# A change to a kernel

A Trainium2 kernel in Tile for eight cores. Each change is traced through the code before it is run; then its result is given, and at the end why.

## The inputs

From the reference program:

~~~python
kernel_name = 'mk_adaln_d1_jaxref_r4_1663d6'
~~~

The reference program's inputs, by name, type and shape, before any split over the cores:

~~~text
L0_attn_hidden_states: bfloat16 [2, 2048, 512]
L0_attn_in_proj_w: bfloat16 [2048, 512]
L0_attn_conv_w: bfloat16 [1024, 1, 4]
L0_attn_conv_b: bfloat16 [1024]
L0_attn_x_proj_w: bfloat16 [160, 1024]
L0_attn_dt_proj_w: bfloat16 [1024, 128]
L0_attn_dt_proj_b: bfloat16 [1024]
L0_attn_A_log: bfloat16 [1024, 16]
L0_attn_D: bfloat16 [1024]
L0_attn_out_proj_w: bfloat16 [512, 1024]
L0_ffn_factors: bfloat16 [8, 512, 512]
L0_ffn_bias: bfloat16 [512]
L0_c: bfloat16 [2, 512]
L0_wmod: bfloat16 [512, 3072]
~~~

## The kernel

This version passes the check below. Parts that the changes do not touch are left out, as marked.

~~~python
from contextlib import ExitStack
import numpy as np
import concourse.bass as bass
from concourse import mybir
BF = mybir.dt.bfloat16
F32 = mybir.dt.float32
AF = mybir.ActivationFunctionType
ALU = mybir.AluOpType
GROUPS = [list(range(8))]
W8 = ("core_a", "core_b", "hbm")
P = 128
NST = 16
EPS = 1e-5
NCH = 4
TC = 512
# ... lines 16 to 29 left out
def kernel(tc, ins, outs):
# ... lines 31 to 39 left out
    with ExitStack() as es:
        const = es.enter_context(tc.sbuf_pool(name="const", bufs=1))
        work = es.enter_context(tc.sbuf_pool(name="work", bufs=2))
        small = es.enter_context(tc.sbuf_pool(name="small", bufs=4))
        bcp = es.enter_context(tc.sbuf_pool(name="bcp", bufs=2))
        scp = es.enter_context(tc.sbuf_pool(name="scp", bufs=3))
        psm = es.enter_context(tc.psum_pool(name="psm", bufs=3))
        psb = es.enter_context(tc.psum_pool(name="psb", bufs=2))
        psy = es.enter_context(tc.psum_pool(name="psy", bufs=1))
# ... lines 49 to 51 left out
        def exchange(dst, src, **word):
            while open_colls:
                yield
            open_colls.append(1)
            ncoll[0] += 1
            with tc.collective(replica_groups=GROUPS, shared_outs=[dst], sems=1, stream=f"x{ncoll[0] % 4}") as cc:
                yield
                (recv,) = cc.sems
                inc = cc.remote_dma_broadcast_einops(dst, src, remote_sem=recv, **word)
                cc.wait_inc(recv, inc, acquire=[dst])
            open_colls.pop()
            yield
        def gather(dst, src, pat="R p f -> S p R f"):
            return exchange(dst, src, repeat=pat)
        def a2a(dst, src, pat="R p S f -> S p R f"):
            return exchange(dst, src, rearrange=pat)
        def run(g):
            for _ in g:
                pass
# ... lines 71 to 73 left out
        nc.scalar.activation(warm[:], zero1[:], AF.Silu)
        pid = nc.sync.partition_id()
        q = pid % 4
        identf = const.tile([P, P], F32, name="identf")
# ... lines 78 to 85 stand in the diff
            for par in range(2):
                nc.sync.dma_start(
# ... lines 88 to 93 stand in the diff
        x4 = x[0].rearrange("(c t) h -> c t h", c=NCH)
        t0 = (q * P + 509) % 512
        nc.sync.dma_start(out=xh[0:3, :], in_=x4[0, bass.ds(t0, 3), :])
# ... lines 97 to 111 stand in the diff
        nc.sync.dma_start(out=dtb[:], in_=ins["L0_attn_dt_proj_b"][:].rearrange("(p o) -> p o", o=1))
        alog = const.tile([P, NST], BF, name="alog")
# ... lines 114 to 121 stand in the diff
        nc.sync.dma_start(out=biasr[:], in_=ins["L0_ffn_bias"][:].rearrange("(o e) -> o e", o=1))
        epst = const.tile([P, 1], F32, name="epst")
        nc.gpsimd.memset(epst[:], EPS)
        nhalf = const.tile([P, 1], F32, name="nhalf")
        nc.gpsimd.memset(nhalf[:], -0.5)
        ident = const.tile([P, P], BF, name="ident")
        nc.vector.tensor_copy(ident[:], identf[:])
# ... lines 129 to 134 stand in the diff
            mvt = small.tile([P, 2], F32, name="mvt")
            nc.vector.bn_aggr(mvt[:rows], st[:rows])
            rs = small.tile([P, 1], F32, name="rs")
            if on_pool:
                ve = small.tile([P, 1], F32, name="ve")
                nc.gpsimd.tensor_tensor(out=ve[:rows], in0=mvt[:rows, 1:2], in1=epst[:rows], op=ALU.add)
                nc.gpsimd.tensor_tensor(out=rs[:rows], in0=ve[:rows], in1=nhalf[:rows], op=ALU.pow)
            else:
                lv = small.tile([P, 1], F32, name="ve")
                nc.scalar.activation(lv[:rows], mvt[:rows, 1:2], AF.Ln, bias=epst[:rows])
                nc.scalar.activation(rs[:rows], lv[:rows], AF.Exp, scale=-0.5)
            return mvt, rs
# ... lines 147 to 208 stand in the diff
                nc.vector.tensor_scalar(out=cdiag[:, i, :], in0=ident[:], scalar1=convwf[:, i:i + 1], scalar2=None, op0=ALU.mult)
            else:
# ... lines 211 to 216 stand in the diff
        m = const.tile([P, 24], F32, name="m")
# ... lines 218 to 243 stand in the diff
            return ap.rearrange("p t (j two) -> p t two j", two=2)
        def par_out(ap):
            return ap.rearrange("p t (two j) -> p t two j", two=2)
        def inproj(chs, e, ):
            nt = len(chs)
            pp = psm.tile([P, nt, w], F32, name="ph", tag="mm")
            for k in range(4):
                nc.tensor.matmul(pp[:], lhsT=WT[0][:, e, k * P:(k + 1) * P], rhs=hTs[chs][:, k, :, :], start=(k == 0), stop=(k == 3))
            return pp
        def evac_h(chs, e, pp, dve):
            hp = work.tile([P, len(chs), w], BF, name=f"hp{len(chs)}", bufs=3)
            if dve:
                nc.vector.tensor_copy(hp[:], pp[:])
            else:
                nc.scalar.activation(hp[:], pp[:], AF.Copy)
            return hp
        def conv(chs, e, hp, pool_, tag):
            pc = pool_.tile([P, len(chs), P], F32, name="pc", tag=tag)
            for t in range(4):
                nc.tensor.matmul(pc[:], lhsT=cdiag[:, e * 4 + t, :], rhs=hp[:, :, t:t + P], start=(t == 0), stop=(t == 3))
            return pc
        def evac_u(u, e, pc, silu):
            nc.scalar.activation(par_out(u[:, e]), deint(pc[:]), AF.Silu if silu else AF.Identity, bias=cbt[:, e:e + 1])
        def gate(chs, e):
            pp = psm.tile([P, len(chs), P], F32, name="pg", tag="mm")
            for k in range(4):
                nc.tensor.matmul(pp[:], lhsT=WT[1][:, e, k * P:(k + 1) * P], rhs=hTs[chs][:, k, :, 3:w], start=(k == 0), stop=(k == 3))
            return pp
# ... lines 272 to 278 stand in the diff
            return t[:].rearrange("p r t f -> p r (t f)")
        def xproj(chs, u):
            nt = len(chs)
            dl = work.tile([P, nt * P], BF, name="dl", bufs=1)
            bc = work.tile([32, nt * P], BF, name="bc", bufs=1)
            pd = psm.tile([P, nt, P], F32, name="pd", tag="mm")
            for e in range(8):
                nc.tensor.matmul(pd[:], lhsT=XPT[:, e, 0:P], rhs=u[:, e], start=(e == 0), stop=(e == 7))
            pb = psm.tile([32, nt, P], F32, name="pb", tag="mm")
            for e in range(8):
# ... lines 289 to 295 stand in the diff
            DLt = recv_tile(nt, f"DL{chs[0]}")
            yield from gather(fl(DLt), dl[:])
            BCd = nc.dram_tensor(f"BC{chs[0]}", [32, nt * 2, 8, 64], BF)
            yield from gather(BCd[:, :, :, :], bc[:].rearrange("p (t j) -> p t j", j=64), "R p t j -> S p t R j")
            for t, c in enumerate(chs):
                DL[c] = DLt[:, :, t, :]
                BC[c] = BCd[:, 2 * t:2 * t + 2, :, :].rearrange("n t r j -> n t (r j)")
        def send_u(chs, u):
            Ut = recv_tile(len(chs), f"U{chs[0]}")
            yield from a2a(fl(Ut), fl(u))
            for t, c in enumerate(chs):
                UA[c] = Ut[:, :, t, :]
        def send_g(chs, gt):
            Gt = recv_tile(len(chs), f"G{chs[0]}")
# ... lines 310 to 348 stand in the diff
        nc.tensor.transpose(tp[:], dtw[:], ident[:])
        dtwt = const.tile([P, P], BF, name="dtwt")
        nc.vector.tensor_copy(dtwt[:], tp[:])
        dtbf = const.tile([P, 1], F32, name="dtbf")
        nc.vector.tensor_copy(dtbf[:], dtb[:])
# ... lines 354 to 356 left out
        nc.vector.tensor_scalar(out=ddiag[:], in0=ident[:], scalar1=dvf[:], scalar2=None, op0=ALU.mult)
        nc.vector.tensor_scalar(out=aneg[:], in0=aneg[:], scalar1=-1.0, scalar2=None, op0=ALU.mult)
        def pview(ap):
            return ap.rearrange("p r (t j) -> p t r j", t=2)
        chunk = [dict() for _ in range(NCH)]
        def prep(c):
            d = chunk[c]
            U = pview(UA[c])
# ... lines 365 to 382 stand in the diff
            yield
            nc.vector.tensor_tensor(out=dt[:], in0=dt[:], in1=e1[:], op=ALU.add)
            dts = work.tile([P, TC], F32, name="dts")
            nc.vector.tensor_tensor(out=dts[:], in0=dt[:, 0, :], in1=dt[:, 1, :], op=ALU.add)
            dtu = work.tile([P, 2, TC], BF, name="dtu")
            nc.vector.tensor_tensor(out=dtu[:].rearrange("p t (r j) -> p t r j", j=64), in0=dt[:].rearrange("p t (r j) -> p t r j", j=64), in1=U, op=ALU.mult)
            d.update(dt=dt, dts=dts, dtu=dtu, U=U)
            yield
        def prep_q0(c):
            d = chunk[c]
            bs = small.tile([16, TC], BF, name="bs", bufs=1)
            nc.sync.dma_start(out=bs[:], in_=BC[c][0:16, 0, :])
            cs = small.tile([16, TC], BF, name="cs", bufs=1)
            nc.sync.dma_start(out=cs[:], in_=BC[c][16:32, 0, :])
            yield
            bcm = small.tile([16, TC], BF, name="bcm", bufs=1)
            nc.vector.tensor_tensor(out=bcm[:], in0=bs[:], in1=cs[:], op=ALU.mult)
            pq = psm.tile([P, TC], F32, name="pq", tag="mm")
            nc.tensor.matmul(pq[:], lhsT=onesb[:], rhs=bcm[:], start=True, stop=True)
            yield
            q0 = work.tile([P, TC], BF, name="q0")
# ... lines 404 to 414 stand in the diff
                normalize(xr[c][:], P, xn[:, t, :], sts[t])
            yield
            hT = hTs[chs]
            prev = None
            for k in range(5):
                cur = None
                if k < 4:
                    cur = psm.tile([P, nt, P], BF, name="tph", tag="mm")
                    for t in range(nt):
# ... lines 424 to 432 stand in the diff
            pps, hps, pcs = {}, {}, {}
# ... lines 434 to 467 stand in the diff
                cur = gate(gchs, e) if e < 8 else None
                if e > 0:
                    evac_g(gt, e - 1, prev, False)
                prev = cur
                yield
        def gates(gchs):
            gt = send_tile(len(gchs), f"g{gchs[0]}")
            yield from gate_raw(gchs, gt)
            f = gt[:].rearrange("p e t f -> p (e t f)")
            nc.scalar.activation(f, f, AF.Silu)
            yield
            yield from send_g(gchs, gt)
        wts = {}
        def out_prep():
            tp = psm.tile([P, 512], BF, name="tpo", tag="mm")
# ... lines 483 to 503 stand in the diff
                    nc.scalar.activation(dg[:], identf[:], AF.Copy, scale=gv[:, k:k + 1])
                    nc.tensor.matmul(rp[:, k * P:(k + 1) * P], lhsT=ones[:], rhs=dg[:], start=True, stop=True)
                yield
# ... lines 507 to 526 stand in the diff
            yield
            nc.sync.dma_start(out=WF, in_=WFd[:, :, :].rearrange("(k t) p e -> (t p) k e", t=2))
            yield
            br = const.tile([1, 512], BF, name="br")
            nc.vector.tensor_tensor(out=br[:], in0=biasr[:], in1=row[0:1, :], op=ALU.mult)
            for k in range(4):
                nc.gpsimd.tensor_tensor(out=WF[:, k, :], in0=WF[:, k, :], in1=row[:], op=ALU.mult)
                yield
# ... lines 535 to 541 stand in the diff
            nc.tensor.matmul(po[:], lhsT=ident[:], rhs=xr[c][:], start=True, stop=False)
            for e in range(8):
                nc.tensor.matmul(po[:], lhsT=YR[:, e, :], rhs=wts["WO"][:, e, :], start=False, stop=(e == 7))
            yield
            mvt, rs = ln_stats(po[:], P, True)
            yield
# ... lines 548 to 557 stand in the diff
            yield
            for k in range(4):
                nc.scalar.activation(h2[:, k, :], tp[:, k, :], AF.Identity, scale=cb1[:, k:k + 1], bias=sb[:, k:k + 1])
            yield
            nc.tensor.matmul(po[:], lhsT=onesb[0:1, :], rhs=wts["br"][:], start=False, stop=False, skip_group_check=True)
# ... lines 563 to 569 stand in the diff
            yield
            for b in range(2):
                for par in range(2):
                    nc.sync.dma_start(
# ... lines 574 to 580 stand in the diff
            if 2 * k < NG:
                c, n = divmod(2 * k, NST)
                Bts[k] = bcp.tile([P, 2, 2, TC], BF, name="Bt", tag="Bt")
                nc.sync.dma_start(out=Bts[k][:], in_=BC[c][n:n + 2].partition_broadcast(P))
        def load_c(k):
            if 2 * k < NG:
                c, n = divmod(2 * k, NST)
                Cts[k] = bcp.tile([P, 2, 2, TC], BF, name="Ct", tag="Ct")
                nc.sync.dma_start(out=Cts[k][:], in_=BC[c][16 + n:18 + n].partition_broadcast(P))
        def exps(g):
# ... lines 591 to 593 left out
            d = chunk[c]
            a01 = scp.tile([P, 2, TC], BF, name="a01", bufs=4)
            nc.scalar.activation(a01[:], d["dt"][:], AF.Exp, scale=aneg[:, n:n + 1])
            a2 = scp.tile([P, TC], F32, name="a2")
            nc.scalar.activation(a2[:], d["dts"][:], AF.Exp, scale=aneg[:, n:n + 1])
            As[g] = (a01, a2)
        def input_b(g):
# ... lines 601 to 603 left out
            b = scp.tile([P, 2, TC], BF, name="b")
            nc.vector.tensor_tensor(out=b[:], in0=chunk[c]["dtu"][:], in1=Bts[g // 2][:, g % 2], op=ALU.mult)
            Bs[g] = b
        def input_p(g):
# ... lines 608 to 610 left out
            pr = scp.tile([P, TC], BF, name="pr", bufs=2)
            nc.vector.tensor_tensor(out=pr[:], in0=As[g][0][:, 1, :], in1=b[:, 0, :], op=ALU.mult)
            pb2 = psb.tile([P, TC], F32, name="pb2")
            nc.tensor.matmul(pb2[:], lhsT=ident[:], rhs=b[:, 1, :], start=True, stop=False)
            nc.tensor.matmul(pb2[:], lhsT=ident[:], rhs=pr[:], start=False, stop=True)
            Bs[g] = pb2
        def scan(g):
            c, n = divmod(g, NST)
            s = S[n // 4]
            a2 = As[g][1]
            pb2 = Bs.pop(g)
            for bb in range(2):
                sl = slice(bb * H, (bb + 1) * H)
                nc.vector.tensor_tensor_scan(out=s[:, n % 4, bb, 1:H + 1], data0=a2[:, sl], data1=pb2[:, sl],
                                             initial=s[:, n % 4, bb, 0:1], op0=ALU.mult, op1=ALU.add)
        def outputs(g):
            c, n = divmod(g, NST)
            s = S[n // 4]
            a01 = As.pop(g)[0]
            z = scp.tile([P, 2, TC], BF, name="z", bufs=4)
            Ct = Cts[g // 2]
            nc.gpsimd.tensor_tensor(out=z[:, 1, :].rearrange("p (b h) -> p b h", b=2), in0=s[:, n % 4, :, 1:H + 1],
                                    in1=Ct[:, g % 2, 1, :].rearrange("p (b h) -> p b h", b=2), op=ALU.mult)
            w_ = scp.tile([P, 2, H], BF, name="w")
            nc.vector.tensor_tensor(out=w_[:], in0=a01[:, 0, :].rearrange("p (b h) -> p b h", b=2), in1=s[:, n % 4, :, 0:H], op=ALU.mult)
            nc.gpsimd.tensor_tensor(out=z[:, 0, :], in0=w_[:].rearrange("p b h -> p (b h)"), in1=Ct[:, g % 2, 0, :], op=ALU.mult)
            if n % 4 == 3 and c < NCH - 1:
                nc.gpsimd.tensor_copy(s[:, :, :, 0:1], s[:, :, :, H:H + 1])
            Zs[g] = z
        def accumulate(g):
# ... lines 641 to 643 left out
            d = chunk[c]
            if n == 0:
                yps[c] = psy.tile([P, 2, TC], F32, name="yp")
                for par in range(2):
                    nc.tensor.matmul(yps[c][:, par, :], lhsT=ddiag[:], rhs=d["U"][:, par], start=True, stop=False)
                nc.tensor.matmul(yps[c][:, 0, :], lhsT=ident[:], rhs=d["q0"][:], start=False, stop=False)
            z = Zs.pop(g)
# ... lines 651 to 675 stand in the diff
        load_b(1)
        load_c(1)
        exps(0)
# ... lines 679 to 681 left out
        for g in range(NG):
            for start, rate, make in TASKS:
                if start == g:
                    tasks.append((rate, make()))
# ... lines 686 to 697 left out
            for t in list(tasks):
                for _ in range(t[0]):
                    if next(t[1], "end") == "end":
                        tasks.remove(t)
                        break
        for t in tasks:
            run(t[1])
        for g in range(NG - LAG, NG):
            accumulate(g)
        finish_y(NCH - 1)
        run(out_phase(NCH - 1))
~~~

## The check

Each version is built for the chip and then run in the instruction-level simulator with its race detector on. The run must end, and the outputs must be finite and agree with the reference within bounds. A version can fail by a data race, a semaphore race, a deadlock, NaN or inf, wrong values, a read of memory that it has not written, or a refusal by the build. The simulator fills memory that was never written with NaN and refuses most reads of bytes that still belong to an earlier tile. Tile gives a tile its slot at its first write; tiles of one tag take their slots in the order in which the code first writes them, while other ready work may be reordered; a deadlock over slots is found when the kernel is built. The race detector takes semaphore waits and drains, with what follows from them, as order. Queue order serves between TensorE's matmuls and transposes, except in the row-tile case below; on another engine it does not order a compute instruction's write after an earlier compute instruction's read, whatever the distance. It also counts as data races, when nothing orders them, two engines on one PSUM bank and 32-partition quadrant, reads included; two matmuls from different row tiles of one tiling mode into one bank and quadrant; and two Pool instructions in which different Q7 cores both read or both write the same 16 partitions, the cores being counted from each operand's start partition. A wait on an engine's compute instruction covers its earlier compute instructions. Most reads of SBUF or PSUM bytes last written under another tensor's name are refused, padding included.

## Change 1, to the kernel above

~~~diff
--- before.py
+++ after.py
@@ -78,8 +78,6 @@
         nc.scalar.dma_start(out=identf[:], in_=ident_dram[:, :])
         cmod = const.tile([8, P], BF, name="cmod")
         nc.scalar.dma_start(out=cmod[:], in_=ins["L0_c"][:, :].rearrange("b (k p) -> (b k) p", p=P))
-        wmod = bcp.tile([P, 4, 384], BF, name="wmod", tag="Ct")
-        nc.scalar.dma_start(out=wmod[:], in_=ins["L0_wmod"][:, :].rearrange("(k p) n -> p k n", p=P))
         win = bcp.tile([P, 2, 512], BF, name="win", tag="Bt")
         xr = [const.tile([P, 512], BF, name=f"xr{c}") for c in range(NCH)]
         def load_x(c):
@@ -88,6 +86,8 @@
                     out=xr[c][par * 64:par * 64 + 64, :],
                     in_=x[0, bass.ds(q * P + c * TC, P), :].rearrange("(j two) h -> two j h", two=2)[par])
         nc.sync.dma_start(out=win[:, 0, :], in_=ins["L0_attn_in_proj_w"][bass.ds(pid * P, P), :])
+        wmod = bcp.tile([P, 4, 384], BF, name="wmod", tag="Ct")
+        nc.sync.dma_start(out=wmod[:], in_=ins["L0_wmod"][:, :].rearrange("(k p) n -> p k n", p=P))
         load_x(0)
         xh = const.tile([P, 512], BF, name="xh")
         nc.vector.memset(xh[:], 0.0)
@@ -97,15 +97,16 @@
         nc.sync.dma_start(out=xh[3:12, :], in_=x4[bass.ds((q + 3) // 4, 3), bass.ds(t0, 3), :])
         tab = const.tile([P, 4], F32, name="tab")
         nc.sync.dma_start(out=tab[:], in_=table_dram[bass.ds(pid, 1), :].rearrange("a b -> (a b)").partition_broadcast(P))
-        nc.sync.dma_start(out=win[:, 1, :], in_=ins["L0_attn_in_proj_w"][bass.ds(pid * P + 1024, P), :])
         convw = const.tile([P, 8, 4], BF, name="convw")
         nc.sync.dma_start(out=convw[:], in_=ins["L0_attn_conv_w"][:, :, :].rearrange("(k p) o t -> p k (o t)", p=P))
-        convb = const.tile([8, P], BF, name="convb")
-        nc.sync.dma_start(out=convb[:], in_=ins["L0_attn_conv_b"][:].rearrange("(k p) -> k p", p=P))
         wxp0 = const.tile([P, P], BF, name="wxp0")
         nc.sync.dma_start(out=wxp0[:], in_=ins["L0_attn_x_proj_w"][0:P, :])
         wxp1 = const.tile([32, P], BF, name="wxp1")
         nc.sync.dma_start(out=wxp1[:], in_=ins["L0_attn_x_proj_w"][P:160, :])
+        convb = const.tile([8, P], BF, name="convb")
+        nc.sync.dma_start(out=convb[:], in_=ins["L0_attn_conv_b"][:].rearrange("(k p) -> k p", p=P))
+        load_x(1)
+        nc.sync.dma_start(out=win[:, 1, :], in_=ins["L0_attn_in_proj_w"][bass.ds(pid * P + 1024, P), :])
         dtw = const.tile([P, P], BF, name="dtw")
         nc.sync.dma_start(out=dtw[:], in_=ins["L0_attn_dt_proj_w"][:, :])
         dtb = const.tile([P, 1], BF, name="dtb")
@@ -114,8 +115,8 @@
         nc.sync.dma_start(out=alog[:], in_=ins["L0_attn_A_log"][:, :])
         dvec = const.tile([P, 1], BF, name="dvec")
         nc.sync.dma_start(out=dvec[:], in_=ins["L0_attn_D"][:].rearrange("(p o) -> p o", o=1))
-        for c in range(1, NCH):
-            load_x(c)
+        load_x(2)
+        load_x(3)
         wout = const.tile([P, 4, P], BF, name="wout")
         nc.sync.dma_start(out=wout[:], in_=ins["L0_attn_out_proj_w"][:, :].rearrange("(k p) e -> p k e", p=P))
         biasr = const.tile([1, 512], BF, name="biasr")
@@ -129,6 +130,10 @@
         ones = const.tile([P, P], F32, name="ones")
         onesb = const.tile([16, P], BF, name="onesb")
         S = [const.tile([P, 4, 2, H + 2], BF, name=f"S{g}") for g in range(4)]
+        for g in range(4):
+            nc.gpsimd.memset(S[g][:, :, :, 0:1], 0.0)
+        nc.gpsimd.memset(onesb[:], 1.0)
+        nc.gpsimd.memset(ones[:], 1.0)
         def ln_stats(src, rows, on_pool):
             st = small.tile([P, 6], F32, name="st")
             nc.vector.bn_stats(st[:rows], src)
@@ -147,62 +152,53 @@
         def normalize(src, rows, dst, st):
             nc.vector.tensor_scalar(out=dst, in0=src, scalar1=st[0][:rows, 0:1], scalar2=st[1][:rows],
                                     op0=ALU.subtract, op1=ALU.mult)
+        WT = [const.tile([P, 8, 512], BF, name=f"WT{a}") for a in range(2)]
+        wt_my = [const.tile([P, 512], BF, name=f"wt_my{a}") for a in range(2)]
+        gW = gather(WT[0][:], wt_my[0][:])
+        next(gW)
+        def transpose_w(a):
+            tp = psm.tile([P, 512], BF, name="tpw", tag="mm")
+            for k in range(4):
+                nc.tensor.transpose(tp[:, k * P:(k + 1) * P], win[:, a, k * P:(k + 1) * P], ident[:])
+            return tp
+        ctp = psm.tile([P, 8], BF, name="ctp", tag="mm")
+        nc.tensor.transpose(ctp[:], cmod[:], ident[0:8, 0:8])
+        csil = const.tile([P, 8], BF, name="csil")
+        nc.scalar.activation(csil[:], ctp[:], AF.Silu)
+        tp0 = transpose_w(0)
+        nc.vector.tensor_copy(wt_my[0][:], tp0[:])
+        run(gW)
         mods = const.tile([P, 6], F32, name="mods")
         modall = const.tile([P, 8, 6], F32, name="modall")
         gmod = gather(modall[:], mods[:])
         next(gmod)
-        ctp = psm.tile([P, 8], BF, name="ctp", tag="mm")
-        nc.tensor.transpose(ctp[:], cmod[:], ident[0:8, 0:8])
-        csil = const.tile([P, 8], BF, name="csil")
-        nc.scalar.activation(csil[:], ctp[:], AF.Silu)
-        WT = [const.tile([P, 8, 512], BF, name=f"WT{a}") for a in range(2)]
-        wt_my = [const.tile([P, 512], BF, name=f"wt_my{a}") for a in range(2)]
-        def transpose_w(a):
-            tp = psm.tile([P, 512], BF, name="tpw", tag="mm")
-            for k in range(4):
-                nc.tensor.transpose(tp[:, k * P:(k + 1) * P], win[:, a, k * P:(k + 1) * P], ident[:])
-            return tp
-        tp0 = transpose_w(0)
         modp = psm.tile([P, 3, 2], F32, name="modp", tag="mm")
         for j in range(3):
             for k in range(4):
                 nc.tensor.matmul(modp[:, j, :], lhsT=wmod[:, k, j * P:(j + 1) * P],
                                  rhs=csil[:, k::4], start=(k == 0), stop=(k == 3))
-        nc.vector.tensor_copy(wt_my[0][:], tp0[:])
+        xn0 = work.tile([P, 512], BF, name="xn0", bufs=1)
+        st0 = ln_stats(xr[0][:], P, True)
         nc.vector.tensor_copy(mods[:], modp[:].rearrange("p j b -> p (j b)"))
         run(gmod)
-        gW = gather(WT[0][:], wt_my[0][:])
-        run(gW)
-        xnA = work.tile([P, 1, 512], BF, name="xnA", tag="e1", bufs=1)
-        st0 = ln_stats(xr[0][:], P, True)
         sth = ln_stats(xh[:], P, True)
+        normalize(xr[0][:], P, xn0[:], st0)
+        normalize(xh[:], P, xh[:], sth)
+        tx = psm.tile([P, 4, P], BF, name="tx", tag="mm")
+        for k in range(4):
+            nc.tensor.transpose(tx[:, k, :], xn0[:, k * P:(k + 1) * P], ident[:])
+        th = psm.tile([P, 4, 12], BF, name="th", tag="po", bufs=1)
+        for k in range(4):
+            nc.tensor.transpose(th[:, k, :], xh[0:12, k * P:(k + 1) * P], ident[0:12, 0:12])
+        pwarm = psy.tile([P, 2, TC], F32, name="pwarm", tag="yp")
+        for _ in range(14):
+            nc.tensor.matmul(pwarm[:, 0, :], lhsT=ident[:], rhs=xr[0][:], start=True, stop=True)
         XPT = const.tile([P, 8, 160], BF, name="XPT")
         xp_my = const.tile([P, 160], BF, name="xp_my")
         gX = gather(XPT[:], xp_my[:])
         next(gX)
-        normalize(xr[0][:], P, xnA[:, 0, :], st0)
-        normalize(xh[:], P, xh[:], sth)
-        xhn = xh
-        cbp = psm.tile([P, 8], BF, name="cbp", tag="mm")
-        nc.tensor.transpose(cbp[:], convb[:], ident[0:8, 0:8])
-        cbt = const.tile([P, 8], F32, name="cbt")
-        nc.vector.tensor_copy(cbt[:], cbp[:])
         convwf = const.tile([P, 32], F32, name="convwf")
         nc.vector.tensor_copy(convwf[:], convw[:].rearrange("p k t -> p (k t)"))
-        tpx = psm.tile([P, 160], BF, name="tpx", tag="mm")
-        nc.tensor.transpose(tpx[:, 0:P], wxp0[:], ident[:])
-        nc.tensor.transpose(tpx[:, P:160], wxp1[:], ident[0:32, 0:32])
-        nc.vector.tensor_copy(xp_my[:], tpx[:])
-        run(gX)
-        gG = gather(WT[1][:], wt_my[1][:])
-        next(gG)
-        tp1 = transpose_w(1)
-        nc.scalar.activation(wt_my[1][:], tp1[:], AF.Copy)
-        run(gG)
-        for g in range(4):
-            nc.gpsimd.memset(S[g][:, :, :, 0:1], 0.0)
-        nc.gpsimd.memset(onesb[:], 1.0)
-        nc.gpsimd.memset(ones[:], 1.0)
         cdiag = work.tile([P, 32, P], BF, name="cdiag", tag="OR", bufs=1)
         def conv_diag(i):
             if i % 8 < 4:
@@ -211,6 +207,17 @@
                 nc.scalar.activation(cdiag[:, i, :], ident[:], AF.Copy, scale=convwf[:, i:i + 1])
         for i in range(16):
             conv_diag(i)
+        tpx = psm.tile([P, 160], BF, name="tpx", tag="mm")
+        nc.tensor.transpose(tpx[:, 0:P], wxp0[:], ident[:])
+        nc.tensor.transpose(tpx[:, P:160], wxp1[:], ident[0:32, 0:32])
+        nc.vector.tensor_copy(xp_my[:], tpx[:])
+        run(gX)
+        cbp = psm.tile([P, 8], BF, name="cbp", tag="mm")
+        nc.tensor.transpose(cbp[:], convb[:], ident[0:8, 0:8])
+        cbt = const.tile([P, 8], F32, name="cbt")
+        nc.vector.tensor_copy(cbt[:], cbp[:])
+        gG = gather(WT[1][:], wt_my[1][:])
+        next(gG)
         mv3 = modall[:].rearrange("p r (j b) -> p (r j) b", b=2)
         mtmp = const.tile([P, 24], F32, name="mtmp")
         nc.vector.tensor_scalar(out=mtmp[:], in0=mv3[:, :, 0], scalar1=tab[:, 0:1], scalar2=None, op0=ALU.mult)
@@ -218,26 +225,25 @@
         nc.vector.scalar_tensor_tensor(out=m[:], in0=mv3[:, :, 1], scalar=tab[:, 1:2], in1=mtmp[:], op0=ALU.mult, op1=ALU.add)
         ca1 = const.tile([P, 4], F32, name="ca1")
         nc.vector.tensor_scalar(out=ca1[:], in0=m[:, 4:8], scalar1=1.0, scalar2=None, op0=ALU.add)
-        cb1 = const.tile([P, 4], F32, name="cb1")
-        nc.vector.tensor_scalar(out=cb1[:], in0=m[:, 16:20], scalar1=1.0, scalar2=None, op0=ALU.add)
         sa, sb = m[:, 0:4], m[:, 12:16]
         w = P + 3
         hTs = {(0,): const.tile([P, 4, 1, w], BF, name="hT0"),
                (1,): const.tile([P, 4, 1, w], BF, name="hT1"),
                (2, 3): const.tile([P, 4, 2, w], BF, name="hT2")}
-        th = psm.tile([P, 4, P], BF, name="th", tag="mm")
-        tx = psm.tile([P, 4, P], BF, name="tx", tag="mm")
-        for k in range(4):
-            nc.tensor.transpose(tx[:, k, :], xnA[:, 0, k * P:(k + 1) * P], ident[:])
-        for k in range(4):
-            nc.tensor.transpose(th[:, k, :], xhn[:, k * P:(k + 1) * P], ident[:])
-        thv = th[:, :, 0:12].rearrange("p k (c f) -> p k c f", f=3)
+        thv = th[:].rearrange("p k (c f) -> p k c f", f=3)
+        def modulate(eng_scalar, dst, src, k):
+            if eng_scalar:
+                nc.scalar.activation(dst, src, AF.Identity, scale=ca1[:, k:k + 1], bias=sa[:, k:k + 1])
+            else:
+                nc.vector.tensor_scalar(out=dst, in0=src, scalar1=ca1[:, k:k + 1], scalar2=sa[:, k:k + 1], op0=ALU.mult, op1=ALU.add)
+        def in_order(ap):
+            return ap.rearrange("p (j two) -> p two j", two=2)
+        def by_parity(ap):
+            return ap.rearrange("p (two j) -> p two j", two=2)
         h0 = hTs[(0,)]
         for k in range(4):
-            o_ = h0[:, k, 0, 3:w].rearrange("p (j two) -> p two j", two=2)
-            i_ = tx[:, k, :].rearrange("p (two j) -> p two j", two=2)
-            nc.vector.tensor_scalar(out=o_, in0=i_, scalar1=ca1[:, k:k + 1], scalar2=sa[:, k:k + 1], op0=ALU.mult, op1=ALU.add)
-            nc.scalar.activation(h0[:, k, :, 0:3], thv[:, k, 0:1, 0:3], AF.Identity, scale=ca1[:, k:k + 1], bias=sa[:, k:k + 1])
+            modulate(k % 2, in_order(h0[:, k, 0, 3:w]), by_parity(tx[:, k, :]), k)
+            modulate(not k % 2, h0[:, k, :, 0:3], thv[:, k, 0:1, :], k)
         nc.vector.tensor_scalar(out=h0[:, :, 0, 0:3], in0=h0[:, :, 0, 0:3], scalar1=tab[:, 2:3], scalar2=None, op0=ALU.mult)
         UA, GA, DL, BC = [None] * NCH, [None] * NCH, [None] * NCH, [None] * NCH
         def deint(ap):
@@ -272,7 +278,7 @@
         def evac_g(gt, e, pp, silu):
             nc.scalar.activation(par_out(gt[:, e]), deint(pp[:]), AF.Silu if silu else AF.Copy)
         def send_tile(nt, name):
-            return work.tile([P, 8, nt, P], BF, name=name, tag="ugs", bufs=2)
+            return work.tile([P, 8, nt, P], BF, name=name, tag=f"ugs{nt}", bufs=4 if nt == 1 else 1)
         def recv_tile(nt, name):
             return const.tile([P, 8, nt, P], BF, name=name)
         def fl(t):
@@ -289,7 +295,7 @@
                 nc.tensor.matmul(pb[:], lhsT=XPT[:, e, P:160], rhs=u[:, e], start=(e == 0), stop=(e == 7))
             yield
             nc.scalar.activation(dl[:], pd[:].rearrange("p t f -> p (t f)"), AF.Copy)
-            nc.vector.tensor_copy(bc[:], pb[:].rearrange("p t f -> p (t f)"))
+            nc.scalar.activation(bc[:], pb[:].rearrange("p t f -> p (t f)"), AF.Copy)
             yield dl, bc
         def send_dl_bc(chs, dl, bc):
             nt = len(chs)
@@ -310,39 +316,61 @@
             yield from a2a(fl(Gt), fl(gt))
             for t, c in enumerate(chs):
                 GA[c] = Gt[:, :, t, :]
-        c0 = (0,)
+        def front_now(chs, u, act_h, side):
+            pps, hps, pcs = {}, {}, {}
+            pps[0] = inproj(chs, 0)
+            for e in range(9):
+                if e < 7:
+                    pps[e + 1] = inproj(chs, e + 1)
+                if e < 8:
+                    hps[e] = evac_h(chs, e, pps.pop(e), not (act_h and e % 2))
+                    side(e)
+                    pcs[e] = conv(chs, e, hps.pop(e), psb, "pb2")
+                if e > 0:
+                    evac_u(u, e - 1, pcs.pop(e - 1), True)
+        def rest_of_diag(e):
+            if e < 4:
+                for i in range(16 + 4 * e, 20 + 4 * e):
+                    conv_diag(i)
+        c0, c1 = (0,), (1,)
         u0 = send_tile(1, "u0")
-        pps, hps, pcs = {}, {}, {}
-        pps[0] = inproj(c0, 0)
-        for e in range(9):
-            if e < 7:
-                pps[e + 1] = inproj(c0, e + 1)
-            if e < 8:
-                hps[e] = evac_h(c0, e, pps.pop(e), e % 2 == 0)
-                if e < 4:
-                    for i in range(16 + 4 * e, 20 + 4 * e):
-                        conv_diag(i)
-                pcs[e] = conv(c0, e, hps.pop(e), psb, "pb2")
-            if e > 0:
-                evac_u(u0, e - 1, pcs.pop(e - 1), True)
+        front_now(c0, u0, True, rest_of_diag)
+        st1 = ln_stats(xr[1][:], P, True)
+        xn1 = work.tile([P, 512], BF, name="xn0", bufs=1)
+        normalize(xr[1][:], P, xn1[:], st1)
+        xg = xproj(c0, u0)
+        next(xg)
+        tp1 = transpose_w(1)
+        nc.vector.tensor_copy(wt_my[1][:], tp1[:])
+        run(gG)
         su = send_u(c0, u0)
         next(su)
-        xg = xproj(c0, u0)
-        next(xg)
         dl, bc = next(xg)
         run(su)
         run(send_dl_bc(c0, dl, bc))
+        tx1 = psm.tile([P, 4, P], BF, name="tx", tag="mm")
         for k in range(4):
-            nc.vector.tensor_scalar(out=hTs[(1,)][:, k, :, 0:3], in0=thv[:, k, 1:2, 0:3], scalar1=ca1[:, k:k + 1], scalar2=sa[:, k:k + 1], op0=ALU.mult, op1=ALU.add)
-            nc.vector.tensor_scalar(out=hTs[(2, 3)][:, k, :, 0:3], in0=thv[:, k, 2:4, 0:3], scalar1=ca1[:, k:k + 1], scalar2=sa[:, k:k + 1], op0=ALU.mult, op1=ALU.add)
-        g0 = send_tile(1, "g0")
-        pgs = {}
-        for e in range(9):
-            if e < 8:
-                pgs[e] = gate(c0, e)
-            if e > 0:
-                evac_g(g0, e - 1, pgs.pop(e - 1), True)
-        run(send_g(c0, g0))
+            nc.tensor.transpose(tx1[:, k, :], xn1[:, k * P:(k + 1) * P], ident[:])
+        for k in range(4):
+            modulate(0, hTs[c1][:, k, :, 0:3], thv[:, k, 1:2, :], k)
+            modulate(1, in_order(hTs[c1][:, k, 0, 3:w]), by_parity(tx1[:, k, :]), k)
+        u1 = send_tile(1, "u1")
+        front_now(c1, u1, False, lambda e: None)
+        for k in range(4):
+            modulate(0, hTs[(2, 3)][:, k, :, 0:3], thv[:, k, 2:4, :], k)
+        nc.vector.tensor_scalar(out=m[:, 16:20], in0=m[:, 16:20], scalar1=1.0, scalar2=None, op0=ALU.add)
+        cb1 = m[:, 16:20]
+        gvs = {}
+        for nm, i0 in (("ga", 8), ("gb", 20)):
+            g_ = m[:, i0:i0 + 4]
+            sg = const.tile([P, 4], F32, name=nm + "s")
+            nc.vector.tensor_scalar(out=sg[:], in0=g_, scalar1=0.0, scalar2=2.0, op0=ALU.is_ge, op1=ALU.mult)
+            ab = const.tile([P, 4], F32, name=nm + "a")
+            nc.vector.scalar_tensor_tensor(out=ab[:], in0=g_, scalar=-1.0, in1=g_, op0=ALU.mult, op1=ALU.max)
+            nc.vector.tensor_scalar(out=ab[:], in0=ab[:], scalar1=0.25, scalar2=None, op0=ALU.max)
+            gv = const.tile([P, 4], F32, name=nm + "v")
+            nc.vector.scalar_tensor_tensor(out=gv[:], in0=sg[:], scalar=-1.0, in1=ab[:], op0=ALU.add, op1=ALU.mult)
+            gvs[nm] = gv
         aneg = const.tile([P, NST], F32, name="aneg")
         nc.scalar.activation(aneg[:], alog[:], AF.Exp)
         tp = psm.tile([P, P], BF, name="tpd", tag="mm")
@@ -365,18 +393,16 @@
             DLv = pview(DL[c])
             dt = work.tile([P, 2, TC], F32, name="dt")
             e1 = work.tile([P, 2, TC], F32, name="e1", bufs=1)
-            pds = []
             for par in range(2):
                 pd = psm.tile([P, TC], F32, name="pdt", tag="mm")
                 nc.tensor.matmul(pd[:], lhsT=dtwt[:], rhs=DLv[:, par], start=True, stop=True)
-                pds.append(pd)
-            yield
-            for par in range(2):
-                nc.scalar.activation(e1[:, par, :], pds[par][:], AF.Abs, bias=dtbf[:])
+                yield
+                nc.scalar.activation(e1[:, par, :], pd[:], AF.Abs, bias=dtbf[:])
                 if c > 0:
-                    nc.scalar.activation(dt[:, par, :], pds[par][:], AF.Relu, bias=dtbf[:])
+                    nc.scalar.activation(dt[:, par, :], pd[:], AF.Relu, bias=dtbf[:])
                 else:
-                    nc.vector.tensor_scalar(out=dt[:, par, :], in0=pds[par][:], scalar1=dtbf[:], scalar2=0.0, op0=ALU.add, op1=ALU.max)
+                    nc.vector.tensor_scalar(out=dt[:, par, :], in0=pd[:], scalar1=dtbf[:], scalar2=0.0, op0=ALU.add, op1=ALU.max)
+            yield
             nc.scalar.activation(e1[:], e1[:], AF.Exp, scale=-1.0)
             nc.scalar.activation(e1[:], e1[:], AF.Ln, bias=1.0)
             yield
@@ -404,11 +430,12 @@
             nc.vector.tensor_tensor(out=q0[:], in0=pq[:], in1=d["dtu"][:, 0, :], op=ALU.mult)
             d["q0"] = q0
             yield
-        def front(chs, gchs):
+        def front(chs):
             nt = len(chs)
             sts = []
             for c in chs:
                 sts.append(ln_stats(xr[c][:], P, True))
+                yield
             yield
             xn = work.tile([P, nt, 512], BF, name="xn", bufs=1)
             for t, c in enumerate(chs):
@@ -424,9 +451,7 @@
                         nc.tensor.transpose(cur[:, t, :], xn[:, t, k * P:(k + 1) * P], ident[:])
                 if k > 0:
                     for t in range(nt):
-                        o_ = hT[:, k - 1, t, 3:w].rearrange("p (j two) -> p two j", two=2)
-                        i_ = prev[:, t, :].rearrange("p (two j) -> p two j", two=2)
-                        nc.scalar.activation(o_, i_, AF.Identity, scale=ca1[:, k - 1:k], bias=sa[:, k - 1:k])
+                        modulate(1, in_order(hT[:, k - 1, t, 3:w]), by_parity(prev[:, t, :]), k - 1)
                 prev = cur
                 yield
             u = send_tile(nt, f"u{chs[0]}")
@@ -434,34 +459,34 @@
             for e in range(10):
                 if 1 <= e <= 8:
                     hps[e - 1] = evac_h(chs, e - 1, pps.pop(e - 1), False)
+                if e >= 3:
+                    evac_u(u, e - 3, pcs.pop(e - 3), False)
+                if e < 8:
+                    pps[e] = inproj(chs, e)
                 if e >= 2:
                     pcs[e - 2] = conv(chs, e - 2, hps.pop(e - 2), psm, "mm")
-                if e < 8:
-                    pps[e] = inproj(chs, e)
-                if e >= 3:
-                    evac_u(u, e - 3, pcs.pop(e - 3), False)
                 yield
             evac_u(u, 7, pcs.pop(7), False)
-            gt = None
-            if gchs:
-                gt = send_tile(len(gchs), f"g{gchs[0]}")
-                yield from gate_raw(gchs, gt)
-            f = u[:].rearrange("p e t f -> p (e t f)")
-            nc.scalar.activation(f, f, AF.Silu)
-            if gt is not None:
-                f = gt[:].rearrange("p e t f -> p (e t f)")
+            yield
+            for t_ in [u] + [graw[x_] for x_ in (c0, c1)]:
+                f = t_[:].rearrange("p e t f -> p (e t f)")
                 nc.scalar.activation(f, f, AF.Silu)
             yield
-            su = send_u(chs, u)
-            next(su)
+            yield from send_g(c0, graw[c0])
             xg = xproj(chs, u)
             next(xg)
             yield
             dl, bc = next(xg)
-            yield from su
+            yield
+            yield from send_u(chs, u)
             yield from send_dl_bc(chs, dl, bc)
-            if gt is not None:
-                yield from send_g(gchs, gt)
+            yield from send_g(c1, graw[c1])
+        def send1():
+            yield
+            dl, bc = next(xg1)
+            yield
+            yield from send_dl_bc(c1, dl, bc)
+            yield from send_u(c1, u1)
         def gate_raw(gchs, gt):
             prev = None
             for e in range(9):
@@ -483,21 +508,14 @@
             for k in range(4):
                 nc.tensor.transpose(tp[:, k * P:(k + 1) * P], wout[:, k, :], ident[:])
             yield
-            wo_my = work.tile([P, 512], BF, name="wo_my", bufs=1)
+            wo_my = work.tile([P, 512], BF, name="wo_my", tag="xn0", bufs=1)
             nc.scalar.activation(wo_my[:], tp[:], AF.Copy)
             WOF = const.tile([P, 12, 512], BF, name="WOF")
             WO, WF = WOF[:, 0:8], WOF[:, 8:12]
             yield from gather(WO, wo_my[:])
             wts.update(WO=WO, WF=WF)
-            def gate_row(nm, i0):
-                sg = const.tile([P, 4], F32, name=nm + "s")
-                nc.vector.tensor_scalar(out=sg[:], in0=m[:, i0:i0 + 4], scalar1=0.0, scalar2=2.0, op0=ALU.is_ge, op1=ALU.mult)
-                ab = const.tile([P, 4], F32, name=nm + "a")
-                nc.scalar.activation(ab[:], m[:, i0:i0 + 4], AF.Abs)
-                nc.vector.tensor_scalar(out=ab[:], in0=ab[:], scalar1=0.25, scalar2=None, op0=ALU.max)
-                gv = const.tile([P, 4], F32, name=nm + "v")
-                nc.vector.scalar_tensor_tensor(out=gv[:], in0=sg[:], scalar=-1.0, in1=ab[:], op0=ALU.add, op1=ALU.mult)
-                yield
+            def gate_row(nm):
+                gv = gvs[nm]
                 rp = psm.tile([P, 512], F32, name="rp", tag="mm")
                 for k in range(4):
                     dg = work.tile([P, P], F32, name="dg")
@@ -507,20 +525,20 @@
                 row = work.tile([P, 512], BF, name=nm + "row", bufs=1)
                 nc.scalar.activation(row[:], rp[:], AF.Copy)
                 yield row
-            for row in gate_row("ga", 8):
+            for row in gate_row("ga"):
                 yield
             for e in range(8):
                 nc.gpsimd.tensor_tensor(out=WO[:, e, :], in0=WO[:, e, :], in1=row[:], op=ALU.mult)
                 yield
             fac = work.tile([64, 8, 512], BF, name="fac", tag="OR", bufs=1)
             nc.sync.dma_start(out=fac[:], in_=ins["L0_ffn_factors"][:, :, :].rearrange("r p e -> p r e"))
-            for row in gate_row("gb", 20):
+            for row in gate_row("gb"):
                 yield
             pf = psm.tile([64, 512], F32, name="pf", tag="mm")
             for r in range(8):
                 nc.tensor.matmul(pf[:], lhsT=ident[0:64, 0:64], rhs=fac[:, r, :], start=(r == 0), stop=(r == 7))
             yield
-            wf_my = work.tile([64, 512], BF, name="wf_my", bufs=1)
+            wf_my = work.tile([64, 512], BF, name="wf_my", tag="xn0", bufs=1)
             nc.scalar.activation(wf_my[:], pf[:], AF.Copy, scale=float(8 ** -0.5))
             WFd = nc.dram_tensor("WFd", [8, 64, 512], BF)
             yield from gather(WFd[:, :, :], wf_my[:], "R p f -> S R p f")
@@ -535,7 +553,7 @@
             wts.update(br=br)
         def out_phase(c):
             ys = chunk[c]["ys"]
-            YR = work.tile([P, 8, P], BF, name="YR")
+            YR = work.tile([P, 8, P], BF, name="YR", bufs=1)
             yield from a2a(YR[:], ys[:])
             yield
             po = psm.tile([P, 512], F32, name="po", tag="po", bufs=1)
@@ -548,10 +566,10 @@
             nm = small.tile([P, 1], F32, name="nm")
             nc.vector.scalar_tensor_tensor(out=nm[:], in0=mvt[:, 0:1], scalar=-1.0, in1=rs[:], op0=ALU.mult, op1=ALU.mult)
             yield
-            xn2 = work.tile([P, 512], BF, name="xn2")
+            xn2 = work.tile([P, 512], BF, name="xn2", bufs=1)
             nc.scalar.activation(xn2[:], po[:], AF.Identity, scale=rs[:], bias=nm[:])
             yield
-            h2 = work.tile([P, 4, P], BF, name="h2")
+            h2 = work.tile([P, 4, P], BF, name="h2", bufs=1)
             tp = psm.tile([P, 4, P], BF, name="tp2", tag="mm")
             for k in range(4):
                 nc.tensor.transpose(tp[:, k, :], xn2[:, k * P:(k + 1) * P], ident[:])
@@ -563,7 +581,7 @@
             for k in range(4):
                 nc.tensor.matmul(po[:], lhsT=h2[:, k, :], rhs=wts["WF"][:, k, :], start=False, stop=(k == 3), skip_group_check=True)
             yield
-            ot = work.tile([P, 512], BF, name="ot")
+            ot = work.tile([P, 512], BF, name="ot", bufs=1)
             nc.scalar.activation(ot[:], po[:], AF.Copy)
             OR = work.tile([P, 8, 512], BF, name="OR", tag="OR", bufs=1)
             yield from gather(OR[:], ot[:])
@@ -574,7 +592,18 @@
                         out=out[b, c * TC:(c + 1) * TC, :].rearrange("(q j two) h -> two j q h", q=4, two=2)[par],
                         in_=OR[par * 64:par * 64 + 64, 4 * b:4 * b + 4, :])
             yield
-        run(prep(0))
+        pg0 = prep(0)
+        for _ in range(4):
+            next(pg0)
+        graw = {}
+        for chs in (c0, c1):
+            graw[chs] = send_tile(1, f"g{chs[0]}")
+            for e in range(8):
+                pp = gate(chs, e)
+                nc.vector.tensor_copy(par_out(graw[chs][:, e]), deint(pp[:]))
+        run(pg0)
+        xg1 = xproj(c1, u1)
+        next(xg1)
         run(prep_q0(0))
         Bts, Cts, As, Bs, Zs, yps = {}, {}, {}, {}, {}, {}
         def load_b(k):
@@ -651,25 +680,25 @@
             for par in (1, 0):
                 nc.tensor.matmul(yps[c][:, par, :], lhsT=ident[:], rhs=z[:, par, :], start=False, stop=(n == NST - 1))
         def finish_y(c):
-            ys = work.tile([P, 8, P], BF, name="ys")
+            ys = work.tile([P, 8, P], BF, name="ys", bufs=1)
             nc.vector.tensor_tensor(out=pview(ys[:]), in0=yps[c][:].rearrange("p t (r j) -> p t r j", j=64), in1=pview(GA[c]), op=ALU.mult)
             chunk[c]["ys"] = ys
         LAG = 3
         tasks = []
         TASKS = [
-            (0, 3, lambda: front((1,), ())),
-            (10, 1, lambda: prep(1)),
-            (13, 1, lambda: prep_q0(1)),
-            (13, 3, lambda: front((2, 3), (1,))),
-            (16, 2, out_prep),
-            (26, 1, lambda: prep(2)),
-            (28, 1, lambda: out_phase(0)),
-            (30, 1, lambda: prep_q0(2)),
-            (31, 1, lambda: gates((2, 3))),
-            (41, 1, lambda: out_phase(1)),
-            (42, 1, lambda: prep(3)),
-            (46, 1, lambda: prep_q0(3)),
-            (51, 1, lambda: out_phase(2)),
+            (0, 2, send1),
+            (0, 2, lambda: front((2, 3))),
+            (7, 1, lambda: prep(1)),
+            (12, 1, lambda: prep_q0(1)),
+            (18, 1, out_prep),
+            (20, 1, lambda: gates((2, 3))),
+            (24, 1, lambda: prep(2)),
+            (29, 1, lambda: prep_q0(2)),
+            (36, 1, lambda: out_phase(0)),
+            (40, 1, lambda: prep(3)),
+            (45, 1, lambda: prep_q0(3)),
+            (49, 1, lambda: out_phase(1)),
+            (54, 2, lambda: out_phase(2)),
         ]
         load_b(0)
         load_c(0)
~~~

### Trace

1. Hunks in order.
 - `wmod` (tag Ct) moves to the sync queue. The loads of `xr[1]`, `convb` and `win[:,1]` move.
 - The memsets of S, `ones` and `onesb` move up.
 - Startup is reordered: gW before gmod. `xn0` is new. `th` is [P,4,12] in tag "po", and `pwarm` is in tag "yp".
 - `cb1` becomes a slice of `m`. `modulate` is new.
 - `send_tile` uses tags ugs1 (bufs 4) and ugs2 (bufs 1).
 - `bc` is evacuated by ScalarE.
 - Chunk 1's front moves before the loop. The gate vectors are precomputed.
 - `prep` yields per parity. `front` and its sends are reordered. `send1` is added.
 - wo_my and wf_my go to tag xn0. YR, xn2, h2, ot and ys go to bufs=1.
 - The gates are kept raw in `graw`. TASKS has new starts.

2. PSUM. psm has "mm" ×3 and "po" ×1, psb has 2 banks, and psy has one two-bank yp, so 8 banks. `pwarm` names tag "yp". Does a tile with only `name="yp"` use that tag? In the passing code `conv` uses tag "pb2" beside `name="pb2"` in a full PSUM, so name and tag coincide. No bank is added.

3. `th`: `transpose(th[:, k, :], xh[0:12, ...], ident[0:12, 0:12])` writes 12 bf16 columns at byte offset 24k. The count is even and the start 4-byte aligned, so the paired half-word writes of a transpose, as the Trainium skill's PSUM page describes them, land in place. Reads of `thv[:, k, 1:2, :]` start 6 bytes in. Element alignment is enough for PSUM reads. Shapes [P,1,3] and [P,2,3] match the destinations. The last reader is the (2,3) modulate, coded long before the first `po`.

4. tx and th are read alternately by VectorE and ScalarE. Could both be on one bank? They are separate tiles in separate banks, and same-bank pairs within a tensor are serialized by Tile.

5. SBUF: ugs goes from 2×4 KiB to 4×2+4, +4 KiB. xn0 adds 1, wo_my and wf_my remove 2, YR removes 2, ys 2, xn2, h2 and ot 1 each. Net is about −4 KiB.

6. Values. `cb1 = m[:,16:20]` after an in-place +1; nothing else printed reads those columns. `ab = max(-g, g)` is |g|. u2 is evacuated raw, then Silu. graw is copied raw, then Silu in `front` at the list `[u] + [graw...]`. u0 and u1 get Silu at evacuation. Each gets it once.

7. conv diagonals: conv(e) needs 4e..4e+3. 0–15 are built first. `rest_of_diag(0)` builds 16–19, used at e=4, and e=3 builds 28–31, used at e=7. All are in time.

8. Startup collectives: gW, gmod, gX and gG are each opened by `next` and run before the next one opens; gG spans `front_now`, where no other exchange starts. tp1 takes the third mm slot beside pd and pb, whose readers do not need tp1's slot. It is evacuated into wt_my[1] before `run(gG)`.

9. prep(0): yields fall after pd0, pd1, the loop, Ln, and the printed line 383. Four `next` calls stop after Ln, and `run(pg0)` finishes before prep_q0 needs dtu. prep(1) from g=7 needs six steps, so dt is published at g=12, and q0 uses dtu at its third step, g=14. prep(2) from 24 publishes at 29, prep(3) from 40 at 45.

10. Exchanges in the loop. send1 at rate 2: DL opens and closes at g=1, BC at g=2, U at g=3, and UA[1] is set at g=4, before prep(1). front: steps 1–9 normalise and transpose, 10–19 convolve, 21 does the Silus, 22 (g=10) opens G0, 26–31 send U, DL and BC, 32 opens G1, 34 ends at g=16. GA[0] at g=11 precedes finish_y(0), near 18. cdiag's last read is at about g=9, before `fac` (same tag) at g=31.

11. out_prep from 18 at rate 1: WO gather at 19–20, ga row at 21–22, eight WO products at 23–30, fac at 31, pf at 33, WFd gather at 34–35, `br` at 38, `wts.update(br=br)` at 42. The gates send is open at 30–31, apart from these. out_phase(0) from 36: a2a at 36–37, WO matmuls at 39, `wts["br"]` at step 10, g=45. The key exists with three trips to spare.

12. `ys` with bufs=1. accumulate(31) runs at about g=34 with LAG 3, so finish_y(1) is coded before the a2a of ys0 at g=36. The exact lines (686–697) are left out. Does ys1 waiting on ys0's release close a cycle? ys0's reader is the collective, which needs ys0, YR's free slot and earlier exchanges up to WFd. WFd needs wf_my, pf, fac. None needs ys1 or yp(2). Tile's release depends on all accessors, and other ready work may be reordered, so the wait on ys1 delays accumulate(32) but is met. A stall remains, no cycle.

13. Phases 1 (g=49, rate 1) and 2 (g=54, rate 2) overlap. Phase 1's po is written at 52 and read into ot at 59. Phase 2 codes its po at 55. po2 waits on ot1, which waits on h2(1), tp2(1) (coded at 56) and xn2(1). tp2(2) is coded at 57, after tp2(1), so the mm order does not block phase 1. xn2(2) comes at 57, after its slot's read at 56. h2(2) at 58 follows phase 1's matmuls, which run earlier in that trip. ot2 is coded at 59, ahead of ot1's remote read at 60, and OR2 at 60, ahead of OR1's output DMAs at 62. Those reads depend only on phase 1, so again there is delay without a cycle.

14. Could the tail spin on `while open_colls`? Phase 2 opens OR at 60 and closes in the same trip. Phase 1 ends by 63, so nothing is left open when `run` is called.

15. mm pressure at g=24–26: gates holds prev and cur, prep(2) holds pdt. Three are wanted with three slots. evac_g(e−1) does not depend on cur, so prev is freed first.

16. ugs1 holds u0, u1, g0 and g1, exactly four. g2 follows u2 in ugs2, and u2's sends are coded by g=14, before g=20. dl and bc of chunk 1 are sent by g=2, and chunk (2,3) writes them at g=12.

17. New operands: the ScalarE `bc` copy reads PSUM and writes SBUF. VectorE `tensor_copy` into graw has one PSUM input. The Pool memsets only move earlier. Nothing here is illegal.

18. Weighing: no certain fault was found. The riskiest access is the first write of ys1 into the only slot while ys0 is still to be sent. It closes on `yield from a2a(YR[:], ys[:])`, which depends on nothing that waits for ys1. If that closure is wrong, a slot deadlock at build would be the failure. The forecast is a pass.

Verdict before the run: it passes the check (chance of passing: 69 in 100).

### Result

The version deadlocked.

~~~text
concourse.bass_interp.DeadlockException: Deadlock detected!
Tile ys_1984 (needed by I-1985, InstTensorTensor from kernel.py::684) is waiting for a slot of tag 'ys' (without tag= or offset=, a tile's tag is its name) of pool 'work' (bufs=1); all of that tag's slots are held by ys_1479.
Tile a2_2021 (needed by I-2022, InstActivation from kernel.py::627) is waiting for a slot of tag 'a2' (without tag= or offset=, a tile's tag is its name) of pool 'scp' (bufs=3); all of that tag's slots are held by a2_1933, a2_1964, a2_1992.
Tile Ct_2009 (needed by I-2010, InstDMACopy from kernel.py::618) is waiting for a slot of tag 'Ct' (without tag= or offset=, a tile's tag is its name) of pool 'bcp' (bufs=2); all of that tag's slots are held by Ct_1884, Ct_1949.
If the tiles on a line above must be live at the same time, raise bufs= for their tag or give some of them another tag.
Core 0, ins I-1995, InstTensorTensor from kernel.py::634 deadlocked waiting for instruction I-1985, InstTensorTensor from kernel.py::684 to start in instruction I-1995
Core 0, ins I-1996, InstTensorScalarPtr from kernel.py::653 deadlocked waiting for instruction I-1995, InstTensorTensor from kernel.py::634 to start in instruction I-1996
Core 0, ins I-1997, InstTensorScalarPtr from kernel.py::653 deadlocked waiting for instruction I-1996, InstTensorScalarPtr from kernel.py::653 to start in instruction I-1997
Core 0, ins I-1999, InstTensorTensor from kernel.py::641 deadlocked waiting for instruction I-1995, InstTensorTensor from kernel.py::634 to complete in instruction I-1999
Core 0, ins I-1999, InstTensorTensor from kernel.py::641 deadlocked waiting for instruction I-1997, InstTensorScalarPtr from kernel.py::653 to start in instruction I-1999
Core 0, ins I-2001, InstMatmult from kernel.py::643 deadlocked waiting for instruction I-1995, InstTensorTensor from kernel.py::634 to complete in instruction I-2001
[cut]
~~~

## Trying a fix

ys_1984 (line 684, `finish_y(1)`) needs the only `ys` slot, held by ys_1479, the tile of chunk 0. With `LAG` 3 it is coded at g=34, likely before that trip's tasks; the change starts `out_phase(0)` at 36, which sends ys0 at 37. The VectorE product I-1995 and scans I-1996 and I-1997 queue behind I-1985. Pool's z products need such scans and likely precede the send in Pool's queue, closing the cycle that step 12 denied. `bufs=1` set it off. Two slots are needed; starting phase 0 before 34 would read `wts["br"]` before g=42. The same slip: phase 2 codes `ot` at 59 and `OR` at 60, before phase 1's send at 60 and output DMAs at 62. Rate 2 for phase 1 ends those uses at 54 and 55.

~~~diff
--- before.py
+++ after.py
@@ -681,5 +681,5 @@
                 nc.tensor.matmul(yps[c][:, par, :], lhsT=ident[:], rhs=z[:, par, :], start=False, stop=(n == NST - 1))
         def finish_y(c):
-            ys = work.tile([P, 8, P], BF, name="ys", bufs=1)
+            ys = work.tile([P, 8, P], BF, name="ys")
             nc.vector.tensor_tensor(out=pview(ys[:]), in0=yps[c][:].rearrange("p t (r j) -> p t r j", j=64), in1=pview(GA[c]), op=ALU.mult)
             chunk[c]["ys"] = ys
@@ -698,5 +698,5 @@
             (40, 1, lambda: prep(3)),
             (45, 1, lambda: prep_q0(3)),
-            (49, 1, lambda: out_phase(1)),
+            (49, 2, lambda: out_phase(1)),
             (54, 2, lambda: out_phase(2)),
         ]
~~~

ys1 takes the second slot at g=34; ys2 at 50 takes the one ys0 left at 37. The slot costs 2 KiB of the roughly 4 KiB the change freed. Phase 1 at rate 2 writes `po` at 50, `ot` at 54, and codes its DMAs at 55, before phase 2 first writes `po` at 55 or `OR` at 59. A second deadlock or a race in the reordered startup, hidden so far, remains the main risk; a pass is somewhat likelier. Chance of passing: 70 in 100.

The patched version passed the check.

The run confirms that the two edits together suffice; the patched version was not run on a chip. The second slot cures the deadlock and gives up 2 KiB of the saving; rate 2 gives up most of the overlap of phases 1 and 2, which now share only trips 54 to 56, and no run tested either edit alone. "before 34 would read `wts["br"]` before g=42" is wrong as worded for a start at 33, which reads at 42. That start still would not do: its exchange, open from 33 to 34, would hold the WFd gather back one trip, so the key would be set at 43, and its send at 34 would likely still follow ys1's write. "Two slots are needed" therefore holds only against an earlier start of phase 0 by itself. That the send is queued on Pool, behind the z products, is inferred: neither the printed lines nor the printed part of the message shows it.

## Why change 1 failed

The deciding rule, as the message shows it at work: where an engine keeps its instructions in coded order, as under this kernel's `tc.manual_schedule()`, a write that waits for a slot holds the later work of its engine. Under such a fixed order, a slot whose reader is coded after the first write that must take that slot therefore frees only if neither that reader nor anything ahead of it needs the held work. Before the change, two `ys` slots and the start of `out_phase(0)` at 28 protected these lines.

On a chip. The build stops while the instructions are being ordered, so no program exists and nothing reaches a chip.

The trace in hindsight. Step 12 found the pair and closed it wrongly: "the wait on ys1 delays accumulate(32) but is met". It checked what the a2a needs, not what is queued ahead of it on its engine, and took "other ready work may be reordered" to mean that VectorE would run past the ys write.

Step 13 repeats the error. In the failing version po2 is coded at 55, while po1's last reader, `ot`, comes at 59, after phase 1's own `tp2` transposes at 56, which are on the same engine as po2's matmuls. By the same rule that is likely a second deadlock, though no run showed it alone. Its pairs `ot` and `OR` also have the write coded ahead of the last reader. In the patched version rate 2 puts phase 1's `ot` at 54, ahead of po2, and its output DMAs at 55.

Likely, too, ys2 at 50 came before the a2a of ys1, opened at 49 and coded at 50. The second slot covers that pair. Step 18 repeats step 12's false closure, that the a2a "depends on nothing that waits for ys1", and names only that as the risk.

To carry over. When a change cuts a tag's slots, delays a tile's last reader or moves a first write earlier, list in code order that reader and the first write that must take its slot. If the write comes first, trace what stands behind it on its engine, rather than relying on reordering.
